# End of phase one and start of phase two: slot order and earlier preloads, read-back of the last three groups for the column sums, PE tile order in four-tile turns, and order of the first normalised group

A Trainium2 kernel in raw Bass, reviewed for correctness before it was run.

## The reference

~~~python
import numpy as np
import jax
import jax.numpy as jnp
def _softmax(x, axis=-1):
    return jax.nn.softmax(x, axis=axis)
def _gelu(x):
    return jax.nn.gelu(x, approximate=True)
def _silu(x):
    return jax.nn.silu(x)
def _sigmoid(x):
    return jax.nn.sigmoid(x)
def _layernorm(x, axis=-1, eps=1e-05):
    m = jnp.mean(x, axis=axis, keepdims=True)
    v = jnp.var(x, axis=axis, keepdims=True)
    return (x - m) / jnp.sqrt(v + eps)
def _scatter_add(tgt, idx, src, axis=0):
    return tgt.at[idx].add(src)
def _segment_sum(src, seg, n):
    return jax.ops.segment_sum(src, seg, n)
kernel_name = 'mk_gnn_resnorm_d1_gnn_r32_ecaa13'
def setup_inputs(seed: int=0):
    np.random.seed(seed)
    _w = jnp.asarray
    def _rec_inputs():
        import jax
        import jax.numpy as jnp
        _gk = jax.random.key(seed)
        x = -7.329e-05 + 0.9999 * jax.random.normal(jax.random.fold_in(_gk, 1), (50000, 512), jnp.float32)
        _s = jax.random.randint(jax.random.fold_in(_gk, 2), (12500,), 0, 50000, jnp.int32)
        _d = jax.random.randint(jax.random.fold_in(_gk, 3), (12500,), 0, 50000, jnp.int32)
        _loop = jnp.arange(50000, dtype=jnp.int32)
        src = jnp.concatenate([_s, _d, _loop])
        dst = jnp.concatenate([_d, _s, _loop])
        _o = jnp.argsort(dst, stable=True)
        src = src[_o]
        dst = dst[_o]
        return (x, src, dst)
    x, src, dst = _rec_inputs()
    def _L0_gnn_setup():
        import jax, jax.numpy as jnp
        import numpy as np
        N = 3125
        E = 25000
        D_IN = 512
        D_OUT = 512
        EPS = 1e-05
        key = jax.random.key(seed)
        k = jax.random.split(key, 7)
        x = jax.random.normal(k[0], (N, D_IN), dtype=jnp.float32)
        edge_index = jax.random.randint(k[1], (2, E), 0, N, dtype=jnp.int64)
        W_l = jax.random.normal(k[2], (D_OUT, D_IN), dtype=jnp.float32) * 0.02
        b_l = jnp.zeros((D_OUT,), dtype=jnp.float32)
        W_r = jax.random.normal(k[3], (D_OUT, D_IN), dtype=jnp.float32) * 0.02
        gamma = jnp.ones((D_OUT,), dtype=jnp.float32)
        beta = jnp.zeros((D_OUT,), dtype=jnp.float32)
        return {'x': x, 'edge_index': edge_index, 'W_l': W_l, 'b_l': b_l, 'W_r': W_r, 'gamma': gamma, 'beta': beta}
    _L0_gnn_all = _L0_gnn_setup()
    _L0_gnn_in = {k: v for k, v in _L0_gnn_all.items() if k in ('W_l', 'b_l', 'W_r', 'gamma', 'beta')}
    del _L0_gnn_all
    return {'x': x, 'src': src, 'dst': dst, 'L0_gnn_W_l': _L0_gnn_in['W_l'], 'L0_gnn_b_l': _L0_gnn_in['b_l'], 'L0_gnn_W_r': _L0_gnn_in['W_r'], 'L0_gnn_gamma': _L0_gnn_in['gamma'], 'L0_gnn_beta': _L0_gnn_in['beta']}
def reference(x, src, dst, L0_gnn_W_l, L0_gnn_b_l, L0_gnn_W_r, L0_gnn_gamma, L0_gnn_beta):
    import jax
    import jax.numpy as jnp
    def _L0_gnn_ref(x, edge_index, W_l, b_l, W_r, gamma, beta):
        import jax, jax.numpy as jnp
        import numpy as np
        N = 3125
        E = 25000
        D_IN = 512
        D_OUT = 512
        EPS = 1e-05
        n = x.shape[0]
        src, dst = (edge_index[0], edge_index[1])
        summed = jax.ops.segment_sum(x[src], dst, num_segments=n)
        cnt = jax.ops.segment_sum(jnp.ones((src.shape[0],), x.dtype), dst, num_segments=n)
        aggr = summed / jnp.maximum(cnt, 1.0)[:, None]
        h = aggr @ W_l.T + b_l + x @ W_r.T
        mu = jnp.mean(h, axis=0)
        var = jnp.mean(jnp.square(h - mu), axis=0)
        h_norm = (h - mu) * jax.lax.rsqrt(var + EPS) * gamma + beta
        return jax.nn.relu(h_norm)
    edge_index = jnp.stack([src, dst])
    x = _layernorm(x + _L0_gnn_ref(x, edge_index, L0_gnn_W_l, L0_gnn_b_l, L0_gnn_W_r, L0_gnn_gamma, L0_gnn_beta), axis=-1)
    return x
_drawn_inputs = setup_inputs
def setup_inputs(seed=0):
    import zlib
    import numpy as np
    out = dict(_drawn_inputs(seed))
    spreads = {'L0_gnn_b_l': (0.0, 0.1), 'L0_gnn_gamma': (1.0, 0.2), 'L0_gnn_beta': (0.0, 0.1)}
    factors = {}
    for name, (base, spread) in spreads.items():
        noise = np.random.default_rng([zlib.crc32(name.encode()), seed]).standard_normal(out[name].shape)
        drawn = base * np.exp(spread * noise) if base else spread * noise
        out[name] = jnp.asarray(drawn.astype(out[name].dtype))
    for name, factor in factors.items():
        out[name] = (out[name] * factor).astype(out[name].dtype)
    return out
~~~

## The kernel before

This version passed the check below.

Parts that the change does not touch are left out, as marked.

~~~python
from contextlib import ExitStack
import concourse.bass as bass
from concourse import mybir
ALU = mybir.AluOpType
ACT = mybir.ActivationFunctionType
AX = mybir.AxisListType
F32 = mybir.dt.float32
F32R = mybir.dt.float32r
BF16 = mybir.dt.bfloat16
I32 = mybir.dt.int32
U32 = mybir.dt.uint32
P = 128
TG = 5
GR = TG * P
PW = 2 * P
WIN = 10
HW = (6, 7)
HOTS = sum(HW)
H1 = WIN - HW[1]
FRONT = 8
EARLY = 2
BEHIND = 1
REACH = 3
LAG = 3
EMPTY = 1 << 16
EPS = 1e-5
# ... lines 27 to 31 left out
):
    N, D = x.shape
    E = src.shape[0]
    KC = D // P
    G = N // GR
    LAST = N - G * GR
    U = G
    TILES = -(-N // P)
    LAST_ROWS = N - (TILES - 1) * P
    EB = largest_divisor(E, P)
    NB = E // EB
    BP = largest_divisor(NB, P)
    BC = NB // BP
    HALF = WIN // 2 * U
    assert D == KC * P and KC * P == 512 and 0 < LAST <= P and N + 2 * P < EMPTY and HALF <= 512
    assert G % 2 == 0 and (G - FRONT) % 2 == 0 and WIN * EB >= PW and G > FRONT + 8 and NB2 < G - 2
    CW = D + 8
    sum_dram = nc.dram_tensor("sum_scratch", (N, CW), F32).ap()
    mean_dram = nc.dram_tensor("mean_scratch", (N, D), F32).ap()
    h_dram = nc.dram_tensor("h_scratch", (N + 2 * P, D), F32).ap()
    def rows_in(g):
        return LAST if isinstance(g, int) and g == G else P
    def tiles_in(g):
        return 1 if isinstance(g, int) and g == G else TG
    def group_of(t, g):
        if isinstance(g, int) and g == G:
            return t[G * GR:N, :]
        return t[bass.ds(g * GR, GR), :].rearrange("(p t) f -> p t f", t=TG)
    def part_of(tile, g):
        return tile[0:LAST, 0, :] if isinstance(g, int) and g == G else tile
    def stored(g):
        return 8 * (g - g % 2) + 16
    with ExitStack() as ctx:
        def sem(name):
            return ctx.enter_context(nc.semaphore(name))
        def allocator(stack, side="left"):
            return lambda name, shape, dt: stack.enter_context(nc.sbuf_tensor(name, shape, dt, side=side))
        def ps(name):
            return ctx.enter_context(nc.psum_tensor(name, [P, 512], F32))
# ... lines 71 to 166 left out
        xf = sr("xf", [P, 2, 2, D], F32)
        xe = sr("xe", [P, D], F32)
        xe_hi = sr("xe_hi", [P, D], F32R)
        xe_lo = sr("xe_lo", [P, D], F32R)
        dd = sr("dd", [P, 2, D], F32)
        zz = sr("zz", [P, 2, D], F32)
        spread = sr("spread", [P, PW], F32R)
        hot = sr("hot", [P, HOTS, P], BF16)
        hotx = sr("hotx", [P, WIN, P], BF16)
        right.close()
        one.close()
        s2 = allocator(ctx)
        KEPT = 3
        hx = s2("hx", [P, NB2, 2, TG, D], F32)
        hb = [hx[:, i, 0] for i in range(NB2)]
        xb = [hx[:, i, 1] for i in range(NB2)]
        bn = [hb[NB2 - 1][:, i, :] for i in range(5)]
        sum2 = s2("sum2", [P, 4, 8], F32)
        ssq2 = s2("ssq2", [P, 4, 8], F32)
        nm2 = s2("nm2", [P, 4, 8], F32)
        sd2 = s2("sd2", [P, 4, 8], F32)
        rs2 = s2("rs2", [P, 4, 8], F32)
        nr2 = s2("nr2", [P, 4, 8], F32)
        pd = [ps("pd0"), ps("pd1")]
        pe_, px, pz, psl, p6, p7 = (ps(n) for n in ("pe", "px", "pz", "psl", "p6", "p7"))
        banks = [(pe_, px), (pz, psl), (p6, p7)]
        spread_to, turned = (pe_, p6), (px, p7)
        turn = [pe_, px, pz, psl, *pd]
# ... lines 195 to 208 left out
        s_xh, s_xlp, s_xld = sem("x_hi_ready"), sem("x_lo_by_pool"), sem("x_lo_by_vector")
        s_dm, s_ev = sem("h_summed"), sem("h_copied")
        s_st = [sem(f"h_stored{b}") for b in range(2)]
        s_hot, s_slot, s_ct, s_idx, s_wgt = (sem(n) for n in (
            "one_hots_built", "slots_filled", "slots_copied", "indices_ready", "weights_ready"))
        s_is = sem("index_steps")
        s_gn = [sem(f"rows_gathered{h}") for h in range(2)]
        s_gf = [sem(f"neighbours_gathered{h}") for h in range(2)]
        s_ge = sem("extras_gathered")
        s_go = sem("gather_allowed")
        s_t, s_xeh, s_xel, s_spread = (sem(n) for n in (
            "differences_begun", "extras_hi", "extras_lo", "spread_ready"))
        s_e, s_d, s_x, s_dh, s_dl, s_z, s_ze = (sem(n) for n in (
            "extras_spread", "differences_ready", "differences_transposed", "dT_hi_ready", "dT_lo_ready",
            "z_summed", "z_copied"))
        s_sc = [sem(f"z_added{h}") for h in range(2)]
        s_sl = [sem(f"h_loaded{b}") for b in range(2)]
        s_a1, s_sq, s_a2 = sem("sums_taken"), sem("squares_ready"), sem("squares_taken")
        s_fz, s_fzd = sem("dump_cleared"), sem("dump_set")
        s_zero, s_zf, s_blk, s_sle, s_eq, s_er, s_sg, s_ss, s_sp, s_sa, s_scg = (sem(n) for n in (
            "zeros_ready", "general_sums_cleared", "block_free", "edges_loaded", "same_row_steps", "repeats_found",
            "sources_gathered", "sums_gathered", "block_summed", "sums_added", "sums_scattered"))
        s_ml, s_mc, s_mm, s_ms, s_mnext = (sem(n) for n in (
            "sums_loaded", "mean_steps", "means_ready", "means_stored", "means_written"))
        s_c = [sem(f"general_{n}") for n in ("loaded", "difference", "transposed", "hi", "lo", "product", "added",
                                             "stored", "squared", "taken")]
        s_done, s_bs, s_b1, s_b2, s_bnr = (sem(n) for n in (
            "phase_one_done", "columns_summed", "bn_vector", "bn_scalar", "bn_ready"))
        s_h2 = [sem(f"h2_loaded{i}") for i in range(NB2)]
        s_h2e = sem("h2_end_loaded")
# ... lines 239 to 248 left out
        later = [(g, t) for g in range(FRONT, G + 1) for t in range(tiles_in(g))]
        def tiles_by(u):
            if u < 0:
                return TG * (u + EARLY + 1)
            return min(len(later), TG * EARLY - (TG * EARLY - len(later)) * (u + 1) // (U - REACH))
        def tiles_at(u):
            return later[tiles_by(u - 1):tiles_by(u)]
        def lows(u, places):
            return lambda place: [g + 1 for i, (later_by, at) in enumerate(places) if at == place
                                  for n, (g, t) in enumerate(tiles_at(u - later_by)) if n == i and t == 2 and g < G]
        def pair_at(u):
            return u if 0 <= u < U else None
        def sums_at(u):
            return u - LAG if 0 <= u - LAG <= G else None
        def fine(k):
            return k < 1 or k >= G - 1
        def pieces(k):
            return ((0, 2), (2, TG)) if k == G - 1 else ((0, tiles_in(k)),)
        def scales(k):
            return [(t, t + 1) for t in range(tiles_in(k))] if k < 2 or fine(k) else [(0, tiles_in(k))]
        def scaled(k, t):
            return sum(len(scales(j)) for j in range(k)) + 1 + [a <= t < b for a, b in scales(k)].index(True)
        def means(k, t):
            return sum(tiles_in(j) if fine(j) else 1 for j in range(k)) + 1 + (t if fine(k) else 0)
        def by_vector(k):
            return k in (G - 2, G)
        def by_act(k):
            return sum(tiles_in(j) for j in range(k + 1) if not by_vector(j))
        def piece_of(t, k, a, b):
            return group_of(t, k)[:, a:b, :] if k < G else group_of(t, k)
        def piece(tile, k, a, b):
            return tile[:, a:b, :] if k < G else part_of(tile, k)
        @block.sync
        def _(sp):
            def load_xT(g):
                b = g % 2 if isinstance(g, int) else None
                sp.dma_start(raw[:, b, :, 0:LAST] if g == G else raw[:, b],
                             xT_part if g == G else xT_whole[g]).then_inc(s_xt[b], 16)
            load_xT(0)
            for s, w, m in ((s_wl_in, wT_l, 0), (s_wr_in, wT_r, 1)):
# ... lines 289 to 294 left out
            for h in range(2):
                sp.dma_start(h_dram[N + h * P:N + h * P + P, :], scale_b[:]).then_inc(s_fzd, 16)
            def after_group(g, b):
                if not isinstance(g, int) or g + 2 <= G:
                    sp.wait_ge(s_dm, TG * g + TG)
                    if isinstance(g, int) and g + 2 == G:
                        sp.dma_start(raw[:, b, :, 0:LAST], xT_part).then_inc(s_xt[b], 16)
                    else:
                        sp.dma_start(raw[:, b], xT_whole[g + 2]).then_inc(s_xt[b], 16)
                sp.wait_ge(s_ev, TG * g + tiles_in(g))
                sp.dma_start(group_of(h_dram, g), part_of(h_out[:, b], g)).then_inc(s_st[b], 16)
            for g in range(FRONT):
                after_group(g, g % 2)
            def load_sums(g):
                b = g % 2
                sp.wait_ge(s_st[b], stored(g))
                last = min(g + BEHIND, U - 1)
                for h in range(2):
                    sp.wait_ge(s_sc[h], 16 * (last + 1))
                if g >= 2:
                    sp.wait_ge(s_a2, g - 1)
                sp.dma_start(part_of(hs[:, b], g), group_of(h_dram, g)).then_inc(s_sl[b], 16)
            def load2_h(k):
                i = k % NB2
                if k >= NB2:
                    sp.wait_ge(s_os[i], 16 * (k // NB2))
                for a, b in pieces(k):
                    sp.dma_start(piece(hb[i], k, a, b), piece_of(h_dram, k, a, b)).then_inc(s_h2[i] if a == 0 else s_h2e, 16)
            def load2_x(k):
                i = k % NB2
                sp.dma_start(part_of(xb[i], k), group_of(x, k)).then_inc(s_x2[i], 16)
            def load_early():
                sp.wait_ge(s_dm, TG * G + 1)
                sp.wait_ge(s_ev, TG * G + 1)
                sp.wait_ge(s_st[0], stored(G))
                sp.wait_ge(s_st[1], stored(G - 1))
                for k in range(KEPT):
                    load2_h(k)
                    load2_x(k)
            sp.wait_ge(s_flag, 1)
            with sp.If(sp.value_load(left_over[0:1, 0:1], min_val=0, max_val=1) > 0):
                with sp.Fori(0, (G - FRONT) // 2 - 1) as q:
                    for b in range(2):
                        after_group(2 * q + (FRONT + b), b)
                for g in range(G - 2, G + 1):
                    after_group(g, g % 2)
                sp.wait_ge(s_zero, 1)
                with sp.Fori(0, TILES - 1) as d:
                    sp.dma_start(sum_dram[bass.ds(d * P, P), :], e_sum[:]).then_inc(s_zf, 16)
# ... lines 344 to 364 left out
                mean_tile(TILES - 1, LAST_ROWS)
                sp.wait_ge(s_st[0], stored(G))
                sp.wait_ge(s_st[1], stored(G - 1))
                sp.wait_ge(s_ev, TG * G + 1)
                def correct(g):
                    sp.dma_start(part_of(hs[:, 0], g), group_of(mean_dram, g)).then_inc(s_c[0], 16)
                    sp.dma_start(part_of(hs[:, 1], g), group_of(x, g)).then_inc(s_c[0], 16)
                    sp.dma_start(part_of(h_out[:, 0], g), group_of(h_dram, g)).then_inc(s_c[0], 16)
                    sp.wait_ge(s_c[6], TG * g + tiles_in(g))
                    sp.dma_start(group_of(h_dram, g), part_of(h_out[:, 0], g)).then_inc(s_c[7], 16)
                    sp.wait_ge(s_c[7], 16 * g + 16)
                    sp.sem_inc(s_mnext, 1)
                    sp.wait_ge(s_c[9], g + 1)
                    sp.sem_inc(s_mnext, 1)
                with sp.Fori(0, G) as g:
                    correct(g)
                correct(G)
                load_early()
            with sp.Else():
                for u in turns():
                    for g, t in tiles_at(u):
                        if t == tiles_in(g) - 1:
                            after_group(g, g % 2)
                        if g == G:
                            load_early()
                    if sums_at(u + 1) is not None:
                        load_sums(sums_at(u + 1))
            sp.wait_ge(s_done, 1)
            for k in range(KEPT, NB2 - 1):
                load2_h(k)
                load2_x(k)
            sp.wait_ge(s_bnr, 1)
            load2_h(NB2 - 1)
            load2_x(NB2 - 1)
            def store2(k):
                i = k % NB2
                for a, b in pieces(k):
                    if by_vector(k):
                        sp.wait_ge(s_on, 1 + (k == G) * TG + b - 1)
                    else:
                        sp.wait_ge(s_oa, by_act(k) - tiles_in(k) + b)
                    sp.dma_start(piece_of(out, k, a, b), piece(hb[i], k, a, b)).then_inc(s_os[i], 16)
            for k in range(G + 1):
                store2(k)
                if k + NB2 <= G:
                    load2_x(k + NB2)
                if k >= 1 and k - 1 + NB2 <= G:
                    load2_h(k - 1 + NB2)
            for i in range(NB2):
                sp.wait_ge(s_os[i], 16 * sum(len(pieces(k)) for k in range(i, G + 1, NB2)))
        @block.tensor
        def _(pe):
            def product(g, b, t):
                n, i = rows_in(g), (b + t) % 2
                cols = slice(t * P, t * P + n)
                if t == 0:
                    if isinstance(g, int) and g <= FRONT:
                        pe.wait_ge(s_xlp, KC * g + (KC if g > 0 else 1))
                    else:
                        pe.wait_ge(s_xlp, KC * FRONT + KC)
                        pe.wait_ge(s_xld, lo_by_dve(g))
                if not isinstance(g, int) or TG * g + t >= 2:
                    pe.wait_ge(s_ev, TG * g + t - 1)
                for kc in range(KC):
                    if isinstance(g, int) and g == 0 and t == 0:
                        pe.wait_ge(s_xlp, kc + 1)
                        pe.wait_ge(s_wcl, kc + 1)
# ... lines 432 to 435 left out
                    last = pe.matmul(pd[i][0:n, :], lo, wc["hi"][:, kc, :], start=False, stop=kc == KC - 1)
                last.then_inc(s_dm, 1)
            def sum_blocks():
                pe.wait_ge(s_const, 2)
# ... lines 440 to 528 left out
            def correction(u, h):
# ... lines 530 to 532 left out
                if 2 * u + h > 0:
                    pe.wait_ge(s_ze, 2 * u + h)
                times_wl(pz, P, h).then_inc(s_z, 1)
            def sum_columns(m, acc, tiles):
                for t in tiles:
                    last = pe.matmul(pd[m][:], ones_ff[:], acc[:, t, :], start=t == 1, stop=t == 0)
                return last
            pe.wait_ge(s_flag, 1)
            with pe.If(pe.value_load(left_over[0:1, 0:1], min_val=0, max_val=1) > 0):
# ... lines 542 to 552 left out
                def correct(g, t):
# ... lines 554 to 561 left out
                    pe.wait_ge(s_c[4], TG * g + t + 1)
                    if t > 0 or not isinstance(g, int):
                        pe.wait_ge(s_c[6], TG * g + t)
                    times_wl(pz, n).then_inc(s_c[5], 1)
# ... lines 566 to 569 left out
                correct(G, 0)
                pe.wait_ge(s_done, 1)
                for m, acc in enumerate((acc1, acc2)):
                    sum_columns(m, acc, range(1, TG))
                    last = sum_columns(m, acc, (0,))
                last.then_inc(s_bs, 1)
            with pe.Else():
                for u in turns():
                    a, tiles = pair_at(u), tiles_at(u)
                    def plain(i):
                        for g, t in tiles[i:i + 1]:
                            product(g, g % 2, t)
                    if a is not None:
                        spread_extras(a, 0)
                    plain(0)
                    if a is not None:
                        spread_extras(a, 1)
                    plain(1)
                    if a is not None:
                        transpose_difference(a, 0)
                    plain(2)
                    if a is not None:
                        transpose_difference(a, 1)
                    plain(3)
                    if a is not None:
                        correction(a, 0)
                    plain(4)
                    if u + 2 < U:
                        fill_slots(u + 2)
                    if a is not None:
                        correction(a, 1)
                pe.wait_ge(s_a1, G)
                sum_columns(0, acc1, range(1, TG))
                pe.wait_ge(s_a2, G)
                sum_columns(1, acc2, range(1, TG))
                pe.wait_ge(s_a1, G + 1)
                sum_columns(0, acc1, (0,))
                pe.wait_ge(s_a2, G + 1)
                sum_columns(1, acc2, (0,)).then_inc(s_bs, 1)
        @block.scalar
        def _(act):
            def x_high(g, b, kc):
                n = LAST if isinstance(g, int) and g == G else GR
                if kc == 0:
                    act.wait_ge(s_xt[b], 8 * (g - b) + 16)
                    if not isinstance(g, int) or g >= 2:
                        act.wait_ge(s_dm, TG * g - TG)
                act.activation(x_hi[:, b, kc, 0:n], raw[:, b, kc, 0:n], ACT.Copy).then_inc(s_xh, 1)
            def copy_h(g, b, t):
                n = rows_in(g)
                act.wait_ge(s_dm, TG * g + t + 1)
                if t == 0 and (not isinstance(g, int) or g >= 2):
                    act.wait_ge(s_st[b], 8 * (g - b))
                act.activation(h_out[0:n, b, t, :], pd[(b + t) % 2][0:n, :], ACT.Copy).then_inc(s_ev, 1)
            def copy_window(a):
                if a == 0:
# ... lines 626 to 631 left out
            wide, block = EB + 2, BP * EB
            def blocks(first, pattern):
                return bass.AP(dst.tensor, first * EB - 1, [*pattern, [1, wide]])
            act.wait_ge(s_pad, 1)
# ... lines 636 to 648 left out
            for g in range(FRONT):
                for t in range(TG):
                    copy_h(g, g % 2, t)
                    if g >= 1 and t < KC:
                        x_high(g + 1, (g + 1) % 2, t)
                    if g == 0 and t < KC:
                        act.activation(wl["hi"][:, t, :], w_raw[:, 0, t, :], ACT.Copy).then_inc(s_wlh, 1)
                    for a in between.get((g, t), ()):
                        copy_window(a)
            def extras_high(u):
                act.wait_ge(s_ge, 16 * u + 16)
                if u > 0:
                    act.wait_ge(s_e, 2 * u)
                act.activation(xe_hi[:], xe[:], ACT.Copy).then_inc(s_xeh, 1)
            def difference_high(u, h):
                act.wait_ge(s_x, 2 * u + h + 1)
                if u > 0:
                    act.wait_ge(s_z, 2 * u + h - 1)
                act.activation(dT_hi[h][:].rearrange("p c r -> p (c r)"), turned[h][:], ACT.Copy).then_inc(s_dh, 1)
            def copy_z(u, h):
                act.wait_ge(s_z, 2 * u + h + 1)
                act.wait_ge(s_wgt, u + 1)
                if u > 0:
                    act.wait_ge(s_sc[h], 16 * u)
                act.activation(zz[:, h, :], pz[:], ACT.Copy, scale=wgt[:, u % 4, h:h + 1]).then_inc(s_ze, 1)
            def square(g, t):
                n = rows_in(g)
                if t == 0:
                    act.wait_ge(s_a1, g + 1)
                act.activation(hs[0:n, g % 2, t, :], hs[0:n, g % 2, t, :], ACT.Square).then_inc(s_sq, 1)
            act.wait_ge(s_flag, 1)
            with act.If(act.value_load(left_over[0:1, 0:1], min_val=0, max_val=1) > 0):
                with act.Fori(0, (G - FRONT) // 2 - 1) as q:
                    for b in range(2):
                        for t in range(TG):
                            copy_h(2 * q + (FRONT + b), b, t)
                            if t < KC:
                                x_high(2 * q + (FRONT + b + 1), 1 - b, t)
                for g in range(G - 2, G + 1):
                    for t in range(tiles_in(g)):
                        copy_h(g, g % 2, t)
                        if t < KC and g < G:
                            x_high(g + 1, (g + 1) % 2, t)
                def correct(g):
                    for t in range(tiles_in(g)):
                        n = rows_in(g)
                        act.wait_ge(s_c[2], TG * g + t + 1)
                        if t > 0 or not isinstance(g, int):
                            act.wait_ge(s_c[5], TG * g + t)
                        act.activation(dT_hi[0][:, :, 0:n], px[:].rearrange("p (c r) -> p c r", c=KC)[:, :, 0:n],
                                       ACT.Copy).then_inc(s_c[3], 1)
                    act.wait_ge(s_c[6], TG * g + tiles_in(g))
                    act.activation(part_of(hs[:, 1], g), part_of(h_out[:, 0], g), ACT.Square).then_inc(s_c[8], 1)
                with act.Fori(0, G) as g:
                    correct(g)
                correct(G)
            with act.Else():
                for u in turns():
                    a, s, sp_ = pair_at(u), sums_at(u), sums_at(u - 1)
                    tiles = tiles_at(u)
                    def plain(ts):
                        for g, t in ts:
                            copy_h(g, g % 2, t)
# ... lines 712 to 734 left out
            act.wait_ge(s_bs, 1)
            act.activation(bn[1], pd[0][:], ACT.Square, scale=1.0 / N).then_inc(s_b2, 1)
            act.wait_ge(s_b1, 2)
            act.activation(bn[3], bn[2], ACT.Sqrt, bias=eps_c[:]).then_inc(s_b2, 1)
# ... lines 739 to 742 left out
            def squares2(k):
# ... lines 744 to 746 left out
                for t in range(tiles_in(k)):
                    if fine(k):
                        means2(k, t, t + 1)
                    act.wait_ge(s_nm, means(k, t))
                    act.activation(hb[i][0:n, t, :], xb[i][0:n, t, :], ACT.Square, bias=nm2[0:n, k % 4, t:t + 1],
                                   accum_out=ssq2[0:n, k % 4, t:t + 1]).then_inc(s_q2, 1)
                act.wait_ge(s_q2, TG * k + tiles_in(k))
                act.activation(sd2[0:n, k % 4, 0:tiles_in(k)], ssq2[0:n, k % 4, 0:tiles_in(k)], ACT.Sqrt,
                               bias=eps_c[0:n], scale=1.0 / D).then_inc(s_sd, 1)
            def normalise(k):
                i, n = k % NB2, rows_in(k)
                act.wait_ge(s_rs, k + 1)
                for t in range(tiles_in(k)):
                    act.activation(hb[i][0:n, t, :], xb[i][0:n, t, :], ACT.Identity, bias=nr2[0:n, k % 4, t:t + 1],
                                   scale=rs2[0:n, k % 4, t:t + 1]).then_inc(s_oa, 1)
            for k in range(G + 2):
                if k <= G:
                    squares2(k)
                if k >= 1 and not by_vector(k - 1):
                    normalise(k - 1)
        @block.vector
        def _(dve):
            steps = {s_pv: 0, s_gv: 0, s_is: 0}
            def link(ins, s=s_pv):
                steps[s] += 1
                ins.then_inc(s, 1)
                dve.wait_ge(s, steps[s])
            dve.memset(dst_i[0:1, 0, 0:1].bitcast(F32), -1.0)
            dve.memset(dst_i[:, BC - 1, EB + 1:EB + 2].bitcast(F32), 1.0).then_inc(s_pad, 1)
            dve.sem_inc(s_xld, 1)
            dve.memset(eps_c[:], EPS)
# ... lines 778 to 928 left out
            def begin(u, h):
                dve.wait_ge(s_gn[h], 16 * u + 16)
                dve.wait_ge(s_gf[h], 16 * u + 16)
                dve.wait_ge(s_wgt, u + 1)
                b = u % 2
# ... lines 934 to 943 left out
                dve.wait_ge(s_t, 2 * u + h + 1)
                if u > 0:
                    dve.wait_ge(s_x, 2 * u + h - 1)
                dve.tensor_tensor(dd[:, h, :], spread_to[h][:], xf[:, u % 2, h, :], ALU.add).then_inc(s_d, 1)
            def difference_low(u, h):
                dve.wait_ge(s_dh, 2 * u + h + 1)
                if u > 0:
                    dve.wait_ge(s_z, 2 * u + h - 1)
                dve.tensor_tensor(dT_lo[h][:].rearrange("p c r -> p (c r)"), turned[h][:],
                                  dT_hi[h][:].rearrange("p c r -> p (c r)").bitcast(F32), ALU.subtract).then_inc(s_dl, 1)
            def take_sums(g):
                n, t = rows_in(g), tiles_in(g)
                dve.wait_ge(s_sl[g % 2], stored(g))
                dve.wait_ge(s_clear, 1)
                if g > 0:
                    dve.wait_ge(s_a1, g)
                dve.tensor_tensor(acc1[0:n, 0:t], acc1[0:n, 0:t], hs[0:n, g % 2, 0:t], ALU.add).then_inc(s_a1, 1)
            def take_squares(g):
                n, t = rows_in(g), tiles_in(g)
                dve.wait_ge(s_sq, TG * g + t)
                if g > 0:
                    dve.wait_ge(s_a2, g)
                dve.tensor_tensor(acc2[0:n, 0:t], acc2[0:n, 0:t], hs[0:n, g % 2, 0:t], ALU.add).then_inc(s_a2, 1)
            dve.wait_ge(s_flag, 1)
            with dve.If(dve.value_load(left_over[0:1, 0:1], min_val=0, max_val=1) > 0):
                with dve.Fori(0, (G - FRONT) // 2 - 1) as q:
                    for b in range(2):
                        for kc in range(KC):
                            x_low(2 * q + (FRONT + b + 1), 1 - b, kc)
                for g in range(G - 1, G + 1):
                    for kc in range(KC):
                        x_low(g, g % 2, kc)
                dve.wait_ge(s_clear, 2)
                link(dve.memset(e_x[:], 1.0), s_gv)
                dve.memset(e_sum[:], 0.0).then_inc(s_zero, 1)
# ... lines 979 to 1005 left out
                def correct(g):
# ... lines 1007 to 1010 left out
                    for t in range(tiles):
# ... lines 1012 to 1014 left out
                        dve.wait_ge(s_c[5], TG * g + t + 1)
                        dve.tensor_tensor(h_out[0:m, 0, t, :], pz[0:m, :], h_out[0:m, 0, t, :], ALU.add).then_inc(s_c[6], 1)
                    dve.wait_ge(s_c[6], TG * g + tiles)
                    dve.tensor_tensor(acc1[0:m, 0:tiles], acc1[0:m, 0:tiles], h_out[0:m, 0, 0:tiles], ALU.add)
                    dve.wait_ge(s_c[8], g + 1)
                    dve.tensor_tensor(acc2[0:m, 0:tiles], acc2[0:m, 0:tiles], hs[0:m, 1, 0:tiles], ALU.add).then_inc(s_c[9], 1)
                    dve.wait_ge(s_c[9], g + 1)
                with dve.Fori(0, G) as g:
                    correct(g)
                correct(G)
                dve.sem_inc(s_done, 1)
            with dve.Else():
                for u in turns():
                    p = pair_at(u)
                    low = lows(u, ((0, 1), (0, 2), (0, 3), (0, 4), (1, 0)))
                    def x_lows(place):
                        for g in low(place):
                            for kc in range(KC):
                                x_low(g, g % 2, kc)
                    if p is not None:
                        difference(p, 0)
                    x_lows(0)
                    if 0 <= u + 2 < U:
                        one_hots(u + 2)
                    if p is not None:
                        difference(p, 1)
                    x_lows(1)
                    if sums_at(u - 1) is not None:
                        take_squares(sums_at(u - 1))
                    if p is not None:
                        difference_low(p, 0)
                    x_lows(2)
                    if p is not None:
                        difference_low(p, 1)
                    x_lows(3)
                    if sums_at(u) is not None:
                        take_sums(sums_at(u))
                    if pair_at(u + 1) is not None:
                        extras_low(u + 1)
                        begin(u + 1, 0)
                        begin(u + 1, 1)
                    x_lows(4)
                    if 0 <= u + 2 < U:
                        indices(u + 2)
                take_squares(G)
                dve.wait_ge(s_a1, G + 1)
                dve.wait_ge(s_a2, G + 1)
                dve.sem_inc(s_done, 1)
            dve.wait_ge(s_bs, 1)
            dve.wait_ge(s_vec, 48)
# ... lines 1065 to 1076 left out
            def shift(k, t):
                i, n, m = k % NB2, rows_in(k), TG * k + t
                dve.wait_ge(s_mul, scaled(k, t))
                if m >= len(turn):
                    dve.wait_ge(s_y, m - len(turn) + 1)
                dve.tensor_tensor(turn[m % len(turn)][0:n, :], hb[i][0:n, t, :], p6[0:n, :], ALU.add).then_inc(s_add, 1)
            def sum_y(k, t):
                i, n, m = k % NB2, rows_in(k), TG * k + t
                dve.wait_ge(s_add, m + 1)
                dve.scalar_tensor_tensor(xb[i][0:n, t, :], turn[m % len(turn)][0:n, :], 0.0, xb[i][0:n, t, :],
                                         ALU.max, ALU.add, accum_out=sum2[0:n, k % 4, t:t + 1]).then_inc(s_y, 1)
            def invert(k):
                n, r, t = rows_in(k), k % 4, tiles_in(k)
                dve.wait_ge(s_sd, k + 1)
# ... lines 1091 to 1093 left out
                dve.tensor_tensor(nr2[0:n, r, 0:t], nm2[0:n, r, 0:t], inverse[r][0:n, 0:t], ALU.mult).then_inc(s_rs, 1)
            def normalise(k):
                i, n = k % NB2, rows_in(k)
                dve.wait_ge(s_rs, k + 1)
                for t in range(tiles_in(k)):
                    dve.tensor_scalar(hb[i][0:n, t, :], xb[i][0:n, t, :], nm2[0:n, k % 4, t:t + 1], rs2[0:n, k % 4, t:t + 1],
                                      ALU.add, ALU.mult).then_inc(s_on, 1)
            for k in range(G + 1):
                tiles = tiles_in(k)
                dve.wait_ge(s_x2[k % NB2], 16 * (k // NB2) + 16)
                if k >= 4:
                    dve.wait_ge(s_oa, TG * (k - 3))
                shift(k, 0)
                for t in range(tiles):
                    if t + 1 < tiles:
                        shift(k, t + 1)
                    sum_y(k, t)
                if k >= 1:
                    invert(k - 1)
                    if by_vector(k - 1):
                        normalise(k - 1)
            invert(G)
            normalise(G)
        @block.gpsimd
        def _(pool):
            def number(t, pattern, base, channel):
                return pool.iota(t, pattern, base=base, channel_multiplier=channel, allow_small_or_imprecise_dtypes=True)
            pool.memset(ident[:], 0.0)
            pool.memset(tri[:], 1.0)
            pool.memset(ones_ff[:], 1.0)
# ... lines 1124 to 1137 left out
            def x_low(g, b, kc):
                n = LAST if isinstance(g, int) and g == G else GR
                pool.wait_ge(s_xh, KC * g + kc + 1)
                pool.tensor_tensor(x_lo[:, b, kc, 0:n], raw[:, b, kc, 0:n],
# ... lines 1142 to 1155 left out
            pool.memset(acc1[:], 0.0)
            pool.memset(acc2[:], 0.0).then_inc(s_clear, 1)
            def indexed(out, table, of, index, scatter=False):
                by = bass.IndirectOffsetOnAxis(ap=index, axis=0)
# ... lines 1160 to 1177 left out
            with pool.Else():
# ... lines 1179 to 1182 left out
                def gather(u, h):
                    k, b = u % 4, u % 2
                    if h == 0:
                        pool.wait_ge(s_idx, u + 1)
                        if u >= 1:
                            pool.wait_ge(s_xel, u)
                        indexed(xe[:], x[:, :], N, gi[:, k, 4:5]).then_inc(s_ge, 16)
                    if u >= 1:
                        pool.wait_ge(s_t, 2 * u - 1 + h)
                    if u >= 2:
                        pool.wait_ge(s_d, 2 * u - 3 + h)
                    indexed(xn[:, h, :], x[:, :], N, gi[:, k, 2 * h:2 * h + 1]).then_inc(s_gn[h], 16)
                    indexed(xf[:, b, h, :], x[:, :], N, gi[:, k, 2 * h + 1:2 * h + 2]).then_inc(s_gf[h], 16)
                def add_z(u, h):
                    pool.wait_ge(s_ze, 2 * u + h + 1)
                    if u == 0 and h == 0:
                        pool.wait_ge(s_fzd, 32)
                    if h == 0:
                        for g in (u + REACH - 2, u + REACH - 1):
                            g = min(g, G if g % 2 == G % 2 else G - 1)
                            pool.wait_ge(s_st[g % 2], stored(g))
                    by = bass.IndirectOffsetOnAxis(ap=si[:, u % 4, h:h + 1], axis=0)
                    pool.indirect_dma_start(out=h_dram[:, :], out_offset=by, in_=zz[:, h, :], in_offset=None,
# ... lines 1206 to 1226 left out
def kernel(**inputs):
# ... lines 1228 to 1248 left out
    args = [nc.dram_tensor(name, a.shape, mybir.dt.from_np(a.dtype), kind="ExternalInput").ap()
            for name, a in arrays.items()]
    out = nc.dram_tensor("out", x.shape, F32, kind="ExternalOutput").ap()
# ... lines 1252 to 1254 left out
~~~

## The change

The change shortens the passage from phase one (products, neighbour corrections, column sums) to phase two (batch norm, residual, layer norm). Groups 76 and 77 are read back into the idle `h_out` buffers, so their loads need not wait for `hs` to be freed, and group 78 gets its own semaphore. The phase-two slots are renumbered so that six groups can be loaded before the statistics are done, leaving the `h_out` slot for later. A four-tile turn now puts its last product between the two corrections, and group 0 is inverted and normalised at once.

~~~diff
--- before.py
+++ after.py
@@ -175,12 +175,13 @@
         hotx = sr("hotx", [P, WIN, P], BF16)
         right.close()
         one.close()
         s2 = allocator(ctx)
-        KEPT = 3
+        EARLY2, KEPT = 2, 6
         hx = s2("hx", [P, NB2, 2, TG, D], F32)
-        hb = [hx[:, i, 0] for i in range(NB2)]
-        xb = [hx[:, i, 1] for i in range(NB2)]
+        places = (0, 1, 3, 4, 5, 6, 2, 7, 8)
+        hb = [hx[:, i, 0] for i in places]
+        xb = [hx[:, i, 1] for i in places]
         bn = [hb[NB2 - 1][:, i, :] for i in range(5)]
         sum2 = s2("sum2", [P, 4, 8], F32)
         ssq2 = s2("ssq2", [P, 4, 8], F32)
         nm2 = s2("nm2", [P, 4, 8], F32)
@@ -222,8 +223,9 @@
             "extras_spread", "differences_ready", "differences_transposed", "dT_hi_ready", "dT_lo_ready",
             "z_summed", "z_copied"))
         s_sc = [sem(f"z_added{h}") for h in range(2)]
         s_sl = [sem(f"h_loaded{b}") for b in range(2)]
+        s_sle2 = sem("h_end_loaded")
         s_a1, s_sq, s_a2 = sem("sums_taken"), sem("squares_ready"), sem("squares_taken")
         s_fz, s_fzd = sem("dump_cleared"), sem("dump_set")
         s_zero, s_zf, s_blk, s_sle, s_eq, s_er, s_sg, s_ss, s_sp, s_sa, s_scg = (sem(n) for n in (
             "zeros_ready", "general_sums_cleared", "block_free", "edges_loaded", "same_row_steps", "repeats_found",
@@ -257,8 +259,12 @@
             return lambda place: [g + 1 for i, (later_by, at) in enumerate(places) if at == place
                                   for n, (g, t) in enumerate(tiles_at(u - later_by)) if n == i and t == 2 and g < G]
         def pair_at(u):
             return u if 0 <= u < U else None
+        def sums_of(g):
+            return h_out[:, g % 2] if isinstance(g, int) and G - 2 <= g < G else hs[:, g % 2]
+        def read_back(g):
+            return s_sle2 if g == G else s_sl[g % 2]
         def sums_at(u):
             return u - LAG if 0 <= u - LAG <= G else None
         def fine(k):
             return k < 1 or k >= G - 1
@@ -310,11 +316,14 @@
                 sp.wait_ge(s_st[b], stored(g))
                 last = min(g + BEHIND, U - 1)
                 for h in range(2):
                     sp.wait_ge(s_sc[h], 16 * (last + 1))
-                if g >= 2:
-                    sp.wait_ge(s_a2, g - 1)
-                sp.dma_start(part_of(hs[:, b], g), group_of(h_dram, g)).then_inc(s_sl[b], 16)
+                if G - 2 <= g < G:
+                    sp.wait_ge(s_st[0], stored(G))
+                    sp.wait_ge(s_st[1], stored(G - 1))
+                elif g >= 2:
+                    sp.wait_ge(s_a2, g - 1 if g < G else G - 3)
+                sp.dma_start(part_of(sums_of(g), g), group_of(h_dram, g)).then_inc(read_back(g), 16)
             def load2_h(k):
                 i = k % NB2
                 if k >= NB2:
                     sp.wait_ge(s_os[i], 16 * (k // NB2))
@@ -322,14 +331,10 @@
                     sp.dma_start(piece(hb[i], k, a, b), piece_of(h_dram, k, a, b)).then_inc(s_h2[i] if a == 0 else s_h2e, 16)
             def load2_x(k):
                 i = k % NB2
                 sp.dma_start(part_of(xb[i], k), group_of(x, k)).then_inc(s_x2[i], 16)
-            def load_early():
-                sp.wait_ge(s_dm, TG * G + 1)
-                sp.wait_ge(s_ev, TG * G + 1)
-                sp.wait_ge(s_st[0], stored(G))
-                sp.wait_ge(s_st[1], stored(G - 1))
-                for k in range(KEPT):
+            def load2(first, end):
+                for k in range(first, end):
                     load2_h(k)
                     load2_x(k)
             sp.wait_ge(s_flag, 1)
             with sp.If(sp.value_load(left_over[0:1, 0:1], min_val=0, max_val=1) > 0):
@@ -378,25 +383,30 @@
                     sp.sem_inc(s_mnext, 1)
                 with sp.Fori(0, G) as g:
                     correct(g)
                 correct(G)
-                load_early()
+                sp.wait_ge(s_done, 1)
+                load2(0, KEPT)
             with sp.Else():
                 for u in turns():
                     for g, t in tiles_at(u):
                         if t == tiles_in(g) - 1:
                             after_group(g, g % 2)
-                        if g == G:
-                            load_early()
                     if sums_at(u + 1) is not None:
                         load_sums(sums_at(u + 1))
+                    if u == U - 1:
+                        sp.wait_ge(s_ge, 16 * U)
+                        for h in range(2):
+                            sp.wait_ge(s_gn[h], 16 * U)
+                            sp.wait_ge(s_gf[h], 16 * U)
+                        sp.wait_ge(s_dm, TG * G + 1)
+                        load2(0, EARLY2)
+                sp.wait_ge(s_z, 2 * U)
+                load2(EARLY2, KEPT)
             sp.wait_ge(s_done, 1)
-            for k in range(KEPT, NB2 - 1):
-                load2_h(k)
-                load2_x(k)
+            load2(KEPT, NB2 - 1)
             sp.wait_ge(s_bnr, 1)
-            load2_h(NB2 - 1)
-            load2_x(NB2 - 1)
+            load2(NB2 - 1, NB2)
             def store2(k):
                 i = k % NB2
                 for a, b in pieces(k):
                     if by_vector(k):
@@ -589,12 +599,13 @@
                         transpose_difference(a, 0)
                     plain(2)
                     if a is not None:
                         transpose_difference(a, 1)
-                    plain(3)
+                    if len(tiles) == TG:
+                        plain(3)
                     if a is not None:
                         correction(a, 0)
-                    plain(4)
+                    plain(len(tiles) - 1 if len(tiles) < TG else 4)
                     if u + 2 < U:
                         fill_slots(u + 2)
                     if a is not None:
                         correction(a, 1)
@@ -674,9 +685,9 @@
             def square(g, t):
                 n = rows_in(g)
                 if t == 0:
                     act.wait_ge(s_a1, g + 1)
-                act.activation(hs[0:n, g % 2, t, :], hs[0:n, g % 2, t, :], ACT.Square).then_inc(s_sq, 1)
+                act.activation(sums_of(g)[0:n, t, :], sums_of(g)[0:n, t, :], ACT.Square).then_inc(s_sq, 1)
             act.wait_ge(s_flag, 1)
             with act.If(act.value_load(left_over[0:1, 0:1], min_val=0, max_val=1) > 0):
                 with act.Fori(0, (G - FRONT) // 2 - 1) as q:
                     for b in range(2):
@@ -761,9 +772,11 @@
                                    scale=rs2[0:n, k % 4, t:t + 1]).then_inc(s_oa, 1)
             for k in range(G + 2):
                 if k <= G:
                     squares2(k)
-                if k >= 1 and not by_vector(k - 1):
+                if k == 0:
+                    normalise(0)
+                if k >= 2 and not by_vector(k - 1):
                     normalise(k - 1)
         @block.vector
         def _(dve):
             steps = {s_pv: 0, s_gv: 0, s_is: 0}
@@ -952,19 +965,19 @@
                 dve.tensor_tensor(dT_lo[h][:].rearrange("p c r -> p (c r)"), turned[h][:],
                                   dT_hi[h][:].rearrange("p c r -> p (c r)").bitcast(F32), ALU.subtract).then_inc(s_dl, 1)
             def take_sums(g):
                 n, t = rows_in(g), tiles_in(g)
-                dve.wait_ge(s_sl[g % 2], stored(g))
+                dve.wait_ge(read_back(g), stored(g) if g < G else 16)
                 dve.wait_ge(s_clear, 1)
                 if g > 0:
                     dve.wait_ge(s_a1, g)
-                dve.tensor_tensor(acc1[0:n, 0:t], acc1[0:n, 0:t], hs[0:n, g % 2, 0:t], ALU.add).then_inc(s_a1, 1)
+                dve.tensor_tensor(acc1[0:n, 0:t], acc1[0:n, 0:t], sums_of(g)[0:n, 0:t], ALU.add).then_inc(s_a1, 1)
             def take_squares(g):
                 n, t = rows_in(g), tiles_in(g)
                 dve.wait_ge(s_sq, TG * g + t)
                 if g > 0:
                     dve.wait_ge(s_a2, g)
-                dve.tensor_tensor(acc2[0:n, 0:t], acc2[0:n, 0:t], hs[0:n, g % 2, 0:t], ALU.add).then_inc(s_a2, 1)
+                dve.tensor_tensor(acc2[0:n, 0:t], acc2[0:n, 0:t], sums_of(g)[0:n, 0:t], ALU.add).then_inc(s_a2, 1)
             dve.wait_ge(s_flag, 1)
             with dve.If(dve.value_load(left_over[0:1, 0:1], min_val=0, max_val=1) > 0):
                 with dve.Fori(0, (G - FRONT) // 2 - 1) as q:
                     for b in range(2):
@@ -1038,9 +1051,9 @@
                         one_hots(u + 2)
                     if p is not None:
                         difference(p, 1)
                     x_lows(1)
-                    if sums_at(u - 1) is not None:
+                    if u < U and sums_at(u - 1) is not None:
                         take_squares(sums_at(u - 1))
                     if p is not None:
                         difference_low(p, 0)
                     x_lows(2)
@@ -1048,8 +1061,10 @@
                         difference_low(p, 1)
                     x_lows(3)
                     if sums_at(u) is not None:
                         take_sums(sums_at(u))
+                    if u >= U:
+                        take_squares(sums_at(u - 1))
                     if pair_at(u + 1) is not None:
                         extras_low(u + 1)
                         begin(u + 1, 0)
                         begin(u + 1, 1)
@@ -1107,9 +1122,11 @@
                 for t in range(tiles):
                     if t + 1 < tiles:
                         shift(k, t + 1)
                     sum_y(k, t)
-                if k >= 1:
+                if k == 0:
+                    invert(0)
+                if k >= 2:
                     invert(k - 1)
                     if by_vector(k - 1):
                         normalise(k - 1)
             invert(G)
~~~

## The check

The check is the build for the chip, then a run in the instruction-level simulator with its race detector on. The run must end, and the outputs must be finite and agree with the reference within bounds. The ways it can end:

A. it passes
B. a data race: two accesses to the same memory (SBUF, PSUM or DRAM) that nothing orders, a PSUM bank conflict among them
C. a semaphore race: a wait that different increments can meet, or an increment or clear that is not ordered with a wait and can change what the wait sees
D. deadlock or hang: instructions wait on each other for ever, whether the build finds the cycle, the simulator stops, or the run times out
E. NaN or inf turns up in an output or on the way
F. wrong values: finite, but they differ from the reference by more than the check allows
G. a read of memory that was never written or still holds another tile's data, or an access out of bounds
H. the build refuses the kernel: no space, an operand or instruction that the hardware rules do not allow, or a check of the builder such as low-precision accumulation
I. the chip stops the program with an error

## The review, before the run

Sizes: N=50000, GR=640, so G=U=78 and LAST=80. `places` implies NB2=9. A slot is 20480 bytes per partition, the same as a `[P, 2, TG, D]` fp32 `h_out`.

**Read-back semaphores (least trusted).** `load_sums(g)` increments `s_sl[g % 2]`, and only `take_sums(g)` on DVE waits on it.
- Before, each load waited `s_a2 >= g - 1`. That put it after `take_squares(g - 2)`, hence after the wait for load g-2, so one load per parity was outstanding.
- For g=76 and 77 that wait is gone. What remains is `s_st[0] >= stored(G)`, `s_st[1] >= stored(G - 1)` and `s_sc[h] >= 16 * 78`.
- Parity 1: load 75 is issued in sync turn 77 and takes `s_sl[1]` from 592 to 608. Load 77 is issued in turn 79 and takes it to 624. DVE waits for 608 in `take_sums(75)`, in its turn 78.
- `s_sc >= 16*78` follows from `add_z(77)`, `copy_z(77, 1)`, `correction(77, 1)` and `difference_low(77, 1)`. The DVE step is in turn 77, before `take_sums(75)`. The gather waits reach back only to DVE turn 75. The store waits concern phase-one products.
- So nothing orders load 77 after load 75's completion or after DVE's wait. Increments of both can make up 608.
- Parity 0 has the same shape: load 76 against `take_sums(74)`, which follows `difference_low(77, 1)` in DVE turn 77. The elided ACT order might close this pair, but not 75/77.
- The Trainium skill, "DMA: Bandwidth & Descriptors", says two in-flight DMAs sharing a semaphore can satisfy a wait before the first has landed, and that issue from one engine gives no completion order.
- `s_sle2` removes this for 76/78 only. Other DMA semaphores here are kept to one outstanding transfer or waited for in full; `s_h2e` exists for that reason.

**`hs` and `h_out` data.** Loads 76 and 77 enter `h_out` after both final stores, so the bytes are free. Load 78 enters `hs[:, 0]`, last used by group 74, and `s_a2 >= G - 3 = 75` means group 74 is taken. ACT squares and DVE sums both use `sums_of(g)`. Safe.

**Phase-two slots.** Slots 0 and 1 load after `s_dm >= TG*G + 1`. The old code also loaded them then, so the last products cover their former contents. Slots 3 to 6 load after `s_z >= 2U`, with `s_sc` already complete, so weights, differences, `zz` and indices are finished. Slots 2 and 7 wait for `s_done`; slot 8 waits for `s_bnr`. `bn` stays on physical slot 8. The elided allocations leave some doubt whether `hs` and the accumulators lie outside slots 3 to 6. The h rows of groups 0 to 5 are final by then.

**Gather totals.** Each of `s_ge`, `s_gn[h]`, `s_gf[h]` gets 16 per window, 16*78 in all. `gather(77)` needs only DVE turn 75, so the sync wait closes no cycle.

**PE order.** `later` has 351 tiles. Turns 0 to 74 take 4 or 5, and later ones none. With four, tiles 0, 1, 2 and then 3 run once each; `plain(-1)` on an empty list is empty. `correction(a, 0)` needs `difference_high(a, 0)` and `difference_low(a, 0)`. A deadlock would need ACT to copy tile 3 before `difference_high(a, 0)`, which is unlikely.

**DVE order for u >= 78.** Turns 78 to 81 take sums 75 to 78 and squares 74 to 77; `take_squares(G)` follows. Load 78 needs squares 74, taken in turn 78. No cycle.

**Phase-two order.** `invert` runs for 0 at k=0, for 1 to 77 at k=2 to 78, then for G. ACT normalises each non-vector group once. `invert(0)` waits on `squares2(0)`, which needs only group 0 sums. Safe.

**Numerics and shapes.** Accumulation order per accumulator is unchanged, and the views are `[n, t, D]` on both sides. The general branch waits for `s_done` before loading.

Chances: A 32%, B 7%, C 52%, D 4%, E 1%, F 1%, G 1%, H 1%, I 1%.

Forecast: C

## The result

The version failed with a semaphore race.

~~~text
SemaphoreRace: SP (I-973) increments semaphore 167:h_loaded1 from 608 to 624 and is not ordered after DVE (I-22674)'s wait for it >= 608, which can be met by SP (I-951) (incremented it to 608) and also by this update: on hardware the wait may pass after either.
~~~

## The repair

A later version passed the same check. Against the failing version:

~~~diff
--- before.py
+++ after.py
@@ -218,19 +218,19 @@
         s_ge = sem("extras_gathered")
         s_go = sem("gather_allowed")
         s_t, s_xeh, s_xel, s_spread = (sem(n) for n in (
             "differences_begun", "extras_hi", "extras_lo", "spread_ready"))
         s_e, s_d, s_x, s_dh, s_dl, s_z, s_ze = (sem(n) for n in (
             "extras_spread", "differences_ready", "differences_transposed", "dT_hi_ready", "dT_lo_ready",
             "z_summed", "z_copied"))
         s_sc = [sem(f"z_added{h}") for h in range(2)]
         s_sl = [sem(f"h_loaded{b}") for b in range(2)]
-        s_sle2 = sem("h_end_loaded")
+        s_sl_end = [sem(f"h_end_loaded{i}") for i in range(3)]
         s_a1, s_sq, s_a2 = sem("sums_taken"), sem("squares_ready"), sem("squares_taken")
         s_fz, s_fzd = sem("dump_cleared"), sem("dump_set")
         s_zero, s_zf, s_blk, s_sle, s_eq, s_er, s_sg, s_ss, s_sp, s_sa, s_scg = (sem(n) for n in (
             "zeros_ready", "general_sums_cleared", "block_free", "edges_loaded", "same_row_steps", "repeats_found",
             "sources_gathered", "sums_gathered", "block_summed", "sums_added", "sums_scattered"))
         s_ml, s_mc, s_mm, s_ms, s_mnext = (sem(n) for n in (
             "sums_loaded", "mean_steps", "means_ready", "means_stored", "means_written"))
         s_c = [sem(f"general_{n}") for n in ("loaded", "difference", "transposed", "hi", "lo", "product", "added",
                                              "stored", "squared", "taken")]
@@ -257,19 +257,19 @@
             return later[tiles_by(u - 1):tiles_by(u)]
         def lows(u, places):
             return lambda place: [g + 1 for i, (later_by, at) in enumerate(places) if at == place
                                   for n, (g, t) in enumerate(tiles_at(u - later_by)) if n == i and t == 2 and g < G]
         def pair_at(u):
             return u if 0 <= u < U else None
         def sums_of(g):
             return h_out[:, g % 2] if isinstance(g, int) and G - 2 <= g < G else hs[:, g % 2]
         def read_back(g):
-            return s_sle2 if g == G else s_sl[g % 2]
+            return s_sl_end[g - G + 2] if isinstance(g, int) and g >= G - 2 else s_sl[g % 2]
         def sums_at(u):
             return u - LAG if 0 <= u - LAG <= G else None
         def fine(k):
             return k < 1 or k >= G - 1
         def pieces(k):
             return ((0, 2), (2, TG)) if k == G - 1 else ((0, tiles_in(k)),)
         def scales(k):
             return [(t, t + 1) for t in range(tiles_in(k))] if k < 2 or fine(k) else [(0, tiles_in(k))]
         def scaled(k, t):
@@ -598,19 +598,19 @@
                     if a is not None:
                         transpose_difference(a, 0)
                     plain(2)
                     if a is not None:
                         transpose_difference(a, 1)
                     if len(tiles) == TG:
                         plain(3)
                     if a is not None:
                         correction(a, 0)
-                    plain(len(tiles) - 1 if len(tiles) < TG else 4)
+                    plain(3 if len(tiles) < TG else 4)
                     if u + 2 < U:
                         fill_slots(u + 2)
                     if a is not None:
                         correction(a, 1)
                 pe.wait_ge(s_a1, G)
                 sum_columns(0, acc1, range(1, TG))
                 pe.wait_ge(s_a2, G)
                 sum_columns(1, acc2, range(1, TG))
                 pe.wait_ge(s_a1, G + 1)
@@ -960,19 +960,19 @@
                 dve.tensor_tensor(dd[:, h, :], spread_to[h][:], xf[:, u % 2, h, :], ALU.add).then_inc(s_d, 1)
             def difference_low(u, h):
                 dve.wait_ge(s_dh, 2 * u + h + 1)
                 if u > 0:
                     dve.wait_ge(s_z, 2 * u + h - 1)
                 dve.tensor_tensor(dT_lo[h][:].rearrange("p c r -> p (c r)"), turned[h][:],
                                   dT_hi[h][:].rearrange("p c r -> p (c r)").bitcast(F32), ALU.subtract).then_inc(s_dl, 1)
             def take_sums(g):
                 n, t = rows_in(g), tiles_in(g)
-                dve.wait_ge(read_back(g), stored(g) if g < G else 16)
+                dve.wait_ge(read_back(g), stored(g) if g < G - 2 else 16)
                 dve.wait_ge(s_clear, 1)
                 if g > 0:
                     dve.wait_ge(s_a1, g)
                 dve.tensor_tensor(acc1[0:n, 0:t], acc1[0:n, 0:t], sums_of(g)[0:n, 0:t], ALU.add).then_inc(s_a1, 1)
             def take_squares(g):
                 n, t = rows_in(g), tiles_in(g)
                 dve.wait_ge(s_sq, TG * g + t)
                 if g > 0:
                     dve.wait_ge(s_a2, g)
~~~

## Which parts matter

Each of these was run through the same check:

- only the part of the repair at lines 607 to 607 (from `plain(len(tiles) - 1 if len(tiles) < TG else 4)`) of the failing version: failed with a semaphore race, as before
- only the part of the repair at lines 969 to 969 (from `dve.wait_ge(read_back(g), stored(g) if g < G else 16)`) of the failing version: failed with a data race ("RaceCondition: Single-core race (core 0) / WRITE(h_out) without proper synchronization with prior op READ(h_out) which is DVE instruction #2024, but this WRITE is only synchronized with DVE instructions through #2018. The current op is SDMA packets on HWDGE queue of SP (qSPDynamicHW) engines 0,1,2,3,4,5,6,7,8,9,10,11,12,13,14,15 (#245 on engine 0). / Prior Instruction I-22692 : DVE TensorTensor wait:S[squares_taken]>=76 out=[dt.float32@acc2_set:[[2560, 128], [1, 2560]]] in=[dt.float32@acc2_set:[[2560, 128], [1, 2560]], dt.float32@h_out_set:[[5120, 128], ")
- the repair without its part at lines 607 to 607 (from `plain(len(tiles) - 1 if len(tiles) < TG else 4)`) of the failing version: passed the check
- the repair without its part at lines 969 to 969 (from `dve.wait_ge(read_back(g), stored(g) if g < G else 16)`) of the failing version: deadlocked ("DeadlockException: Deadlock detected! / simulate(): machine quiescent with 51 timeline(s) still parked — deadlock: /   core 0 I-12779: parked on DeviceAcquire { device: Engine { engine: PE, component: WAIT_STAGE }, role: OTHER, parts: DeviceParts { mask: 65535, mode: 0 } }")

## Why

**The fault.** `load_sums(g)` increments `read_back(g)`. In the failing version that is `s_sl[g % 2]` for every group except 78. On `s_sl[1]`, group 75 is the 38th load and takes the count from 592 to 608. Group 77 is the 39th and takes it from 608 to 624. `take_sums(75)` waits for `stored(75)` = 8*74 + 16 = 608. So the message's two SP updates are loads 75 and 77, and the DVE wait is the one in `take_sums(75)`.

**What used to order them.** The old `sp.wait_ge(s_a2, g - 1)` made load 77 wait for 76 groups of squares. `take_squares(75)` follows `square(75)`, which follows `take_sums(75)` and its wait. The line guarded the reuse of `hs`, and it also kept one load per semaphore outstanding. Groups 76 and 77 now land in `h_out`, and the new branch replaces the wait with two store waits.

**Why the rest does not order them.** Load 77 still waits for `s_sc[h] >= 16 * 78`. That leads back through `add_z(77, h)`, `copy_z(77, 1)` and `correction(77, 1)` to `difference_low(77, 1)`, in DVE turn 77. `take_sums(75)` is in turn 78, because `sums_at(78)` is 75. The store waits and the `s_dm` wait concern phase-one products, and the gather waits in turn `U - 1` reach back to earlier DVE work. Load 77 may therefore be issued before load 75 has landed. Increments of both can then make up the 608.

**What removes it.** Three lines act together.
- `s_sl_end = [sem(f"h_end_loaded{i}") for i in range(3)]` supplies the semaphores.
- The new `read_back` gives groups 76, 77 and 78 one each, so `s_sl[1]` stops at 608 and only the loads through group 75 count there.
- The new `take_sums` threshold is 16 for those groups, the whole increment of their single load.

This is a cure. Each end wait now needs every increment of exactly one DMA, and no later DMA adds to it.

**What the runs of parts show.**
- The repair without line 607 passed, so that line is not needed. Turns have five, four or no tiles. For four, `len(tiles) - 1` is 3 already, and for none both slices are empty.
- Line 607 alone left the same race.
- Line 969 alone gave a data race. `take_sums(76)` then waited for 16 on `s_sl[0]`, a count that load 0 had already reached. The reported DVE read waits for `squares_taken` >= 76, which is `take_squares(76)` reading `h_out[:, 0]`. Nothing made it wait for load 76.
- The repair without line 969 deadlocked. In code order SP issues load 76, which adds 16 to `s_sl_end[0]`, its only increment. DVE, in `take_sums(76)`, waits there for `stored(76)` = 624, which never comes. DVE thus never reaches `dve.sem_inc(s_done, 1)`, and SP, after its turns, stays at `sp.wait_ge(s_done, 1)`. The printed line names one PE instruction parked for PE's wait stage; which instruction of the code it is cannot be counted out.

**Not settled.** The message names only `h_loaded1`. Loads 74 and 76 had the same form on `s_sl[0]`, and whether the left-out ACT order joined them is not shown. The repair separates that pair too. Restoring the `s_a2 >= g - 1` wait for groups 76 and 77 should also order the semaphore, at the price of the later loads; not run.

## On a chip

It could do harm on a chip: the Trainium skill, "DMA: Bandwidth & Descriptors", says that a later DMA's early engine completions can fill the count an earlier one is waited on for, and that this was seen on trn2 as stale partitions. Here DVE would add stale rows of `hs[:, 1]` into the column sums. By the code five other loads lie between 75 and 77 in SP's order, so one DMA engine would have to run well ahead of another; how often that happens is not shown.

## The review in hindsight

The review was right. It put the read-back semaphores first and did not stop at the buffers: it found the data in `hs` and `h_out` safe and separately asked what orders the two increments.

The deciding step was tracing `s_sc >= 16*78` back to `difference_low(77, 1)` in DVE turn 77 and setting it against `take_sums(75)` in turn 78. With the counts 592, 608 and 624 it gave the message's numbers in advance. It also noticed that the deleted `s_a2` wait had kept one load per parity outstanding, and that `s_sle2` separated only loads 76 and 78.

It was careful with parity 0, where the left-out ACT order might have closed the pair; the printed message names only parity 1. Its judgement that the four-tile PE order was unlikely to deadlock is borne out by the run that passed without line 607.

The one weakness is the 32% left for a pass. The argument for loads 75 and 77 had already covered the `s_sc`, store and gather waits on SP's path, and no open step in it was named that could have saved the version.

## What to carry to other kernels

When a change moves a transfer to another buffer and drops the wait that guarded the old one, check what else that wait ordered, above all the semaphore the transfer increments. For each DMA semaphore, ask whether the next increment can be issued before the consumer's wait for the present count has passed; free buffers do not answer that. When transfers move to semaphores of their own, change the increment and the wait threshold together: one run here with only the threshold changed gave a data race, and one with the semaphores changed but not the threshold deadlocked.
